# A change to a kernel

A Trainium2 kernel in raw Bass. Each change is traced through the code before it is run; then its result is given, and at the end why.

## The inputs

From the reference program:

~~~python
kernel_name = 'mk_macaron_d4_jaxref_r8_278f67'
~~~

The reference program's inputs, by name, type and shape:

~~~text
L0_attn_x: float32 [1, 2048, 128]
L0_attn_Wq: float32 [128, 1024]
L0_attn_Wk: float32 [128, 256]
L0_attn_Wv: float32 [128, 256]
L0_attn_Wconv: float32 [1536, 4]
L0_attn_Wa: float32 [128, 16]
L0_attn_Walpha: float32 [128, 16]
L0_attn_Wb: float32 [128, 4]
L0_attn_A_log: float32 [16]
L0_attn_dt_bias: float32 [16]
L0_attn_norm_w: float32 [64]
L0_attn_Wo: float32 [1024, 128]
L0_ffn_router_w: float32 [8, 128]
L0_ffn_router_b: float32 [8]
L0_ffn_expert_w: float32 [8, 128, 128]
L0_ffn_expert_b: float32 [8, 128]
L1_attn_W_in: float32 [128, 384]
L1_attn_b_in: float32 [384]
L1_attn_W_out: float32 [128, 128]
L1_attn_b_out: float32 [128]
L1_ffn_rw1: float32 [128, 128]
L1_ffn_rb1: float32 [128]
L1_ffn_rw2: float32 [128, 8]
L1_ffn_rb2: float32 [8]
L1_ffn_we1: float32 [8, 128, 512]
L1_ffn_be1: float32 [8, 512]
L1_ffn_we2: float32 [8, 512, 128]
L1_ffn_be2: float32 [8, 128]
L2_attn_guidance_trajectories: float32 [64, 128]
L2_ffn_router_gate: float32 [8, 128]
L2_ffn_w_gate: float32 [8, 512, 128]
L2_ffn_router_up: float32 [8, 128]
L2_ffn_w_up: float32 [8, 512, 128]
L2_ffn_router_down: float32 [8, 512]
L2_ffn_w_down: float32 [8, 128, 512]
L3_attn_a: float32 [128]
L3_attn_b: float32 [128]
L3_attn_w_out: float32 [128, 128]
L3_attn_b_out: float32 [128]
L3_ffn_router_w: float32 [128, 16]
L3_ffn_wg_r: float32 [16, 128, 32]
L3_ffn_wu_r: float32 [16, 128, 32]
L3_ffn_wd_r: float32 [16, 32, 128]
L3_ffn_wg_s: float32 [2, 128, 64]
L3_ffn_wu_s: float32 [2, 128, 64]
L3_ffn_wd_s: float32 [2, 64, 128]
~~~

## The kernel

This version passes the check below. Parts that the changes do not touch are left out, as marked.

~~~python
import numpy as np
import concourse.bass as bass
from concourse import mybir
from contextlib import ExitStack
F32 = mybir.dt.float32
BF16 = mybir.dt.bfloat16
ACT = mybir.ActivationFunctionType
ALU = mybir.AluOpType
AX = mybir.AxisListType
P = 128
D = 128
T = 2048
TB = 512
NB = T // TB
TPB = TB // P
# ... lines 16 to 20 left out
        self.sem, self.start = sem, LEAD
    def at(self, n):
        return n + (self.start + 1)
class Kit:
    def __init__(self, nc, stack):
        self.nc, self.stack = nc, stack
        self.counters = {n: Counter(stack.enter_context(nc.semaphore(n))) for n in COUNTERS}
# ... lines 28 to 33 stand in the diff
    def counter(self, name):
        return self.counters[name]
    def fresh(self, name):
        self.stage_tensors += 1
        return f"{name}_{self.stage_tensors}"
    def passed(self, counts):
        for name, n in counts.items():
            self.counters[name].start += n
class Carve:
    def __init__(self, region):
        self.region, self.used = region, 0
    def __call__(self, name, shape, dtype=F32):
        n = int(np.prod(shape[1:])) // (1 if dtype == F32 else 2)
# ... lines 47 to 54 left out
class Norm:
    def __init__(self, k, st, xn, left=0, apart=False, variance_bank=1, early=False):
        self.k, self.xn, self.left, self.early = k, xn, left, early
        self.bank1 = k.bank[variance_bank]
        self.square, self.sd = st("ln_square", [P, TB]), st("ln_sd", [P, P])
        self.apart = st("ln_apart", [P, TB]) if apart else None
        self.centred = k.counter("ln_centred")
        self.squared = k.counter("ln_squared")
        self.variance = k.counter("ln_variance")
        self.deviation = k.counter("ln_deviation")
# ... lines 65 to 68 left out
    def passed(self):
        if self.early:
            self.k.passed({"ln_copied": NB})
        self.k.passed({n: NB for n in ("ln_centred", "ln_squared", "ln_variance", "ln_deviation", "ln_inverted", "ln_spread",
                                       "ln_normed")})
    def here(self, n):
        return self.xn[:, bass.ds(n * TB + self.left, TB)]
    def pe_centre(self, pe, n):
        if self.early:
            pe.wait_ge(self.copied.sem, self.copied.at(n - 1))
        else:
            pe.wait_ge(self.normed.sem, self.normed.at(n - 1))
        pe.matmul(self.k.bank[0][:, :], self.k.centre[:, :], self.k.x[:, bass.ts(n, TB)],
                  start=True, stop=True).then_inc(self.centred.sem, 1)
    def act_square(self, act, n):
        act.wait_ge(self.centred.sem, self.centred.at(n))
        act.activation(self.square[:, :], self.k.bank[0][:, :], ACT.Square).then_inc(self.squared.sem, 1)
        copy = act.activation(self.here(n) if self.apart is None else self.apart[:, :], self.k.bank[0][:, :], ACT.Copy)
        if self.early:
            copy.then_inc(self.copied.sem, 1)
    def pe_variance(self, pe, n):
        if self.early:
            pe.wait_ge(self.normed.sem, self.normed.at(n - 1))
        pe.wait_ge(self.squared.sem, self.squared.at(n))
        for j in range(TPB):
            mm = pe.matmul(self.bank1[32 * j:32 * j + 32, 0:P], self.k.mean[:, 0:32], self.square[:, j * P:(j + 1) * P],
                           start=True, stop=True)
        mm.then_inc(self.variance.sem, 1)
    def act_deviation(self, act, n):
        act.wait_ge(self.variance.sem, self.variance.at(n))
        act.activation(self.sd[:, :], self.bank1[:, 0:P], ACT.Sqrt,
                       bias=self.k.ln_eps[:, :]).then_inc(self.deviation.sem, 1)
    def dve_invert(self, dve, n):
        dve.wait_ge(self.deviation.sem, self.deviation.at(n))
        dve.reciprocal(self.sd[:, :], self.sd[:, :]).then_inc(self.inverted.sem, 1)
    def pe_spread(self, pe, n):
        pe.wait_ge(self.inverted.sem, self.inverted.at(n))
        for j in range(TPB):
            mm = pe.matmul(self.bank1[:, j * P:(j + 1) * P], self.k.ident[:, 32 * j:32 * j + 1].to_broadcast([P, P]),
                           self.sd[:, :], start=True, stop=True)
        mm.then_inc(self.spread.sem, 1)
    def dve_norm(self, dve, n, scale=None):
        dve.wait_ge(self.spread.sem, self.spread.at(n))
        here = self.here(n) if self.apart is None else self.xn[:, :]
        centred = here if self.apart is None else self.apart[:, :]
        if scale is None:
            last = dve.tensor_tensor(here, self.bank1[:, :], centred, ALU.mult)
        else:
            last = dve.scalar_tensor_tensor(here, self.bank1[:, :], scale, centred, ALU.mult, ALU.mult)
        last.then_inc(self.normed.sem, 1)
class Route:
    def __init__(self, k, st, name, experts, routers, topk, denominator, rows, bias=None):
        self.k, self.E, self.R, self.topk, self.denominator, self.bias = k, experts, routers, topk, denominator, bias
        self.rows = rows
        W = self.W = experts * routers
        G = self.G = TPB * routers
# ... lines 125 to 127 left out
        self.shift = st(name + "_shift", [P, TPB, W])
        self.expo = st(name + "_expo", [P, TPB, W])
# ... lines 130 to 135 left out
        self.parts = k.parts[name]
# ... lines 137 to 139 left out
    def passed(self):
        self.k.passed({n: NB for n in self.names})
    def act_logits_out(self, act, n):
        act.wait_ge(self.logits.sem, self.logits.at(n))
        src = self.k.bank[1][0:self.W, :]
        if self.bias is None:
            act.activation(self.logT[0:self.W, :], src, ACT.Copy).then_inc(self.logits_out.sem, 1)
        else:
            act.activation(self.logT[0:self.W, :], src, ACT.Identity, bias=self.bias).then_inc(self.logits_out.sem, 1)
# ... lines 149 to 159 left out
    def dve_choose(self, dve, n):
        k, E, G, W, g = self.k, self.E, self.G, self.W, self.by_group
        over_e = lambda t: t.unsqueeze(2).to_broadcast([P, G, E])
        tok, shift, score, chosen, rest = map(g, (self.tok, self.shift, self.score, self.chosen, self.rest))
# ... lines 164 to 169 left out
        dve.tensor_tensor(shift, tok, over_e(self.top[:, :]), ALU.subtract).then_inc(self.shifted.sem, 1)
# ... lines 171 to 191 left out
    def dve_weigh(self, dve, n):
        E, G, W, g = self.E, self.G, self.W, self.by_group
        over_e = lambda t: t.unsqueeze(2).to_broadcast([P, G, E])
        expo, chosen, comb, rest = map(g, (self.expo, self.chosen, self.comb, self.rest))
        dve.drain()
        dve.wait_ge(self.exped.sem, self.exped.at(n))
# ... lines 198 to 204 left out
        total = self.sum[:, 1 if self.denominator == "all" else 0, :]
# ... lines 206 to 234 left out
    for step in range(steps):
        norm_step(0, step)
    for step in range(steps):
# ... lines 238 to 240 left out
        for step in range(steps):
# ... lines 242 to 254 left out
        def _(sp):
            for region, array in loads:
                sp.dma_start(region, array).then_inc(k.loaded, 16)
            k.loads += len(loads)
            sp.wait_ge(k.loaded, 16 * k.loads)
# ... lines 260 to 262 left out
        st = lambda name, shape, dt=F32: s.enter_context(nc.sbuf_tensor(k.fresh(name), shape, dt))
        xn = st("xn", [P, T])
        rows = k.rows
        scaled = st("scaled", [P, 2, TB])
        norm = Norm(k, st, xn, variance_bank=5)
        route = Route(k, st, "route", E, 1, 1, "all", rows, bias=w["router_b"])
        spread, scale, used = (k.counter(x) for x in ("spread", "scaled", "expert_used"))
        y_ready, x_done = k.counter("y_ready"), k.counter("x_done")
        bank_y = k.bank[4]
        block = s.enter_context(nc.Block())
# ... lines 273 to 350 left out
            def add_to_x(n):
                dve.wait_ge(y_ready.sem, y_ready.at(n))
                xb = k.x[:, bass.ts(n, TB)]
                dve.scalar_tensor_tensor(xb, bank_y[:, :], 0.5, xb, ALU.mult, ALU.add).then_inc(x_done.sem, 1)
# ... lines 355 to 361 left out
        st = lambda name, shape, dt=F32: s.enter_context(nc.sbuf_tensor(k.fresh(name), shape, dt))
        xn = st("xn", [P, T])
# ... lines 364 to 366 left out
        weight = st("weight", [P, 2, TB])
        weighted = st("weighted", [P, TB])
        norm = Norm(k, st, xn)
# ... lines 370 to 374 left out
        block = s.enter_context(nc.Block())
# ... lines 376 to 505 left out
        st = lambda name, shape, dt=F32: s.enter_context(nc.sbuf_tensor(k.fresh(name), shape, dt))
        xn = st("xn", [P, T])
# ... lines 508 to 512 left out
        weight = st("weight", [P, 2, TB])
        weighted = st("weighted", [P, TB])
        norm = Norm(k, st, xn)
        route = Route(k, st, "route", E, 2, 2, "chosen", rows)
        down_route = Route(k, st, "down_route", E, 1, 2, "chosen", down_rows)
        spread, scale = k.counter("spread"), k.counter("scaled")
        gate_ready, up_ready, gate_silu, inter_ready = (
            k.counter(x) for x in ("gate_ready", "up_ready", "gate_silu", "inter_ready"))
        down_spread, down_spread_out = k.counter("down_spread"), k.counter("down_spread_out")
        y_ready, x_done = k.counter("y_ready"), k.counter("x_done")
        block = s.enter_context(nc.Block())
# ... lines 524 to 746 left out
def shared_routed_ffn(k, w, loads=()):
    nc, E, C = k.nc, 16, 4
    with ExitStack() as s:
        st = lambda name, shape, dt=F32: s.enter_context(nc.sbuf_tensor(k.fresh(name), shape, dt))
        xn = st("xn", [P, T])
# ... lines 752 to 755 left out
        norm = Norm(k, st, xn, variance_bank=7)
# ... lines 757 to 763 left out
        block = s.enter_context(nc.Block())
# ... lines 765 to 835 left out
        def _(dve):
# ... lines 837 to 862 left out
            def add_to_x(n):
                dve.wait_ge(used.sem, used.at(n * C1 + C))
                xb = k.x[:, bass.ts(n, TB)]
                dve.scalar_tensor_tensor(xb, bank_y[:, :], 0.5, xb, ALU.mult, ALU.add).then_inc(x_done.sem, 1)
# ... lines 867 to 871 left out
def scan_attention(k, w):
    nc = k.nc
    with ExitStack() as s:
        st = Carve(k.big_upper)
# ... lines 876 to 878 left out
        norm = Norm(k, st, driven)
        tanh_done, scanned = k.counter("scan_input"), k.counter("scanned")
        y_ready, x_done = k.counter("y_ready"), k.counter("x_done")
        block = s.enter_context(nc.Block())
        @block.tensor
        def _(pe):
            def project(n):
                pe.wait_ge(scanned.sem, scanned.at(n))
                pe.wait_ge(x_done.sem, x_done.at(n - 1))
                pe.matmul(k.bank[2][:, :], w["w_out"], y[:, bass.ds(n * TB + 1, TB)],
                          start=True, stop=True).then_inc(y_ready.sem, 1)
# ... lines 890 to 899 left out
        def _(act):
            act.activation(decay[:, :], w["a"], ACT.Tanh).then_inc(tanh_done.sem, 1)
            act.preload_act_table_set("sqrt_and_others")
            with act.Fori(0, NB) as n:
                norm.act_square(act, n)
                norm.act_deviation(act, n)
        @block.vector
        def _(dve):
# ... lines 908 to 911 left out
            def scan(n):
                dve.drain()
                dve.tensor_tensor_scan(y[:, bass.ds(n * TB + 1, TB)], decay[:, 0:1].to_broadcast([P, TB]),
                                       driven[:, bass.ts(n, TB)], y[:, bass.ds(n * TB, 1)],
                                       ALU.mult, ALU.add).then_inc(scanned.sem, 1)
            def add_to_x(n):
                dve.wait_ge(y_ready.sem, y_ready.at(n))
                xb = k.x[:, bass.ts(n, TB)]
                dve.scalar_tensor_tensor(xb, k.bank[2][:, :], w["b_out"], xb, ALU.add,
                                         ALU.add).then_inc(x_done.sem, 1)
            with dve.Fori(0, NB - 1) as n:
                norm.dve_invert(dve, n + 1)
                scan(n)
                norm.dve_norm(dve, n + 1, scale=w["b"])
                add_to_x(n)
            scan(NB - 1)
            add_to_x(NB - 1)
# ... lines 929 to 1099 stand in the diff
    GROUPS, KT, QB = HEADS // GH, T // P, NB
    STEPS = GROUPS * QB
    SCALE = HD ** -0.5
    TILES_OF = KT * GH
    PAIRS_OF = 2 * GH * TPB
# ... lines 1105 to 1108 left out
    with ExitStack() as s:
        st = lambda name, shape, dt=F32: s.enter_context(nc.sbuf_tensor(k.fresh(name), shape, dt))
        xn = k.big_tail[:, 0:T]
# ... lines 1112 to 1120 left out
        early = Carve(k.probs[:, :])
        norm = Norm(k, early, xn, early=True)
        parts = early("qk_parts", [P, 2, 2, 3, TB], BF16)
        whole = k.big_low[:, 8192:8192 + 4 * TB].rearrange("p (a t) -> p a t", a=4)
        probs = k.probs[:, :].rearrange("p (b h t) -> p b h t", b=2, h=GH)
# ... lines 1126 to 1154 left out
        with nc.Block() as block:
            @block.sync
            def _(sp):
# ... lines 1158 to 1199 left out
                def spread_inverse(i):
# ... lines 1201 to 1205 left out
                    for h in range(GH):
                        sp.dma_start(by_sum[32 * h:32 * h + HD, :],
                                     inverse_rows[h:h + 1, :].to_broadcast([HD, TB])).then_inc(inverse_back.sem, 16)
# ... lines 1209 to 1235 left out
            def _(pool):
                def split_max(i):
# ... lines 1238 to 1240 left out
                    left = neg_max[:, :]
# ... lines 1242 to 1249 left out
                def values(g):
                    if g > 1:
                        pool.wait_ge(summed.sem, summed.at((g - 1) * QB * KT - 1))
                    bias = w["v_bias"][:, g * 32:(g + 1) * 32].rearrange("p (h d) -> p h d", d=HD)
                    for half in range(2):
                        at = slice(half * KT // 2, (half + 1) * KT // 2)
                        last = pool.tensor_tensor(v_group[g % 2][:, at, :, 0:HD],
                                                  v_all[half][:, :, g * 32:(g + 1) * 32].rearrange("p t (h d) -> p t h d", d=HD),
                                                  bias.unsqueeze(1).to_broadcast([P, KT // 2, GH, HD]), ALU.add)
                    last.then_inc(v_ready.sem, 1)
                def normalise(i):
                    pool.wait_ge(inverse_back.sem, dma(inverse_back, GH * (i + 1)))
                    pool.tensor_tensor(sums[:, i % 2, :], sums[:, i % 2, :], by_sum[:, :], ALU.mult).then_inc(normalised.sem, 1)
# ... lines 1263 to 1344 left out
                def project(i, before):
                    pe.wait_ge(normalised.sem, normalised.at(i))
                    pe.wait_ge(row_max.sem, row_max.at(before))
                    pe.matmul(k.bank[7][:, :], w["out"][:, i // QB * D:(i // QB + 1) * D], sums[:, i % 2, :],
                              start=True, stop=True).then_inc(y_ready.sem, 1)
# ... lines 1350 to 1476 left out
                def add_to_x(i):
                    dve.wait_ge(y_ready.sem, y_ready.at(i))
                    xb = k.x[:, i % QB * TB:(i % QB + 1) * TB]
                    if i // QB < GROUPS - 1:
                        last = dve.tensor_tensor(xb, k.bank[7][:, :], xb, ALU.add)
                    else:
                        last = dve.scalar_tensor_tensor(xb, k.bank[7][:, :], w["out_bias"], xb, ALU.add, ALU.add)
                    last.then_inc(x_done.sem, 1)
# ... lines 1485 to 1514 left out
CH = 128
# ... lines 1516 to 1526 left out
    st = Carve(k.big_high)
    xn = st("xn", [P, 3 + TB])
    norm = Norm(k, st, xn[:, 3:], apart=True)
# ... lines 1530 to 1546 left out
    table = k.gates
    made, copied, haloed, convolved, taps_ready = (
        k.counter(n) for n in ("gka_made", "gka_copied", "gka_haloed", "gka_convolved", "gka_taps_ready"))
# ... lines 1550 to 1762 left out
def run_chunks(k, w, scratch, by_head):
    nc = k.nc
    G, R, HD, PAIRS = 4, 4, 64, 2
    since_rows, step_rows = by_head
    st = Carve(k.big_high)
# ... lines 1768 to 1803 left out
    with nc.Block() as block:
# ... lines 1805 to 1911 left out
            def project(c):
                pe.wait_ge(oT_ready.sem, oT_ready.at(c * 2 + 1))
                for i in range(8):
                    mm = pe.matmul(k.bank[7][:, 0:CH], w["out"][:, i, :], oT[:, i, :], start=(i == 0), stop=(i == 7))
                mm.then_inc(y_ready.sem, 1)
# ... lines 1917 to 1948 left out
        def _(act):
# ... lines 1950 to 1966 left out
            def oT_copies(c):
                act.wait_ge(y_ready.sem, y_ready.at(c - 1))
                for p in range(PAIRS):
                    act.wait_ge(o_turned.sem, o_turned.at(c * 2 + p))
                    act.activation(flat(oT[:, 4 * p:4 * p + 4, :]), k.bank[7 - p][:, :], ACT.Copy,
                                   scale=w["norm_w"]).then_inc(oT_ready.sem, 1)
# ... lines 1973 to 1985 left out
        def _(pool):
# ... lines 1987 to 1997 left out
            def keys_until(c, b):
                pool.wait_ge(kv_ready.sem, kv_ready.at(c))
                pool.wait_ge(decay_made.sem, decay_made.at(c * G + (G - 1)))
# ... lines 2001 to 2033 left out
        def _(dve):
            def scan_decays(c, b, gs):
                dve.wait_ge(steps_here.sem, all_of(steps_here, c))
                dve.wait_ge(kd_ready.sem, kd_ready.at(c * 2 - 3))
                for g in gs:
                    dve.tensor_tensor_scan(flat(decay[b][:, g, :, :]), steps[b][:, g, :], flat(own_step[:, :, :]), 0.0,
                                           ALU.mult, ALU.add).then_inc(decay_made.sem, 1)
# ... lines 2041 to 2050 left out
            def next_x(c, b, u):
                for p in range(PAIRS):
                    dve.wait_ge(u_made.sem, u_made.at(c * 6 + (2 * u + p)))
                    dve.scalar_tensor_tensor(flat(x_new[:, p, :, :]), k.bank[4 + p][:, :], -0.25,
                                             flat(qkv[b][:, 4 * p:4 * p + 4, :]), ALU.mult, ALU.add).then_inc(x_ready.sem, 1)
            def keys_values(c, b, again=True):
# ... lines 2057 to 2061 left out
                for v, col in ((0, 20), (1, 16)):
                    for p in range(PAIRS):
                        last = dve.tensor_tensor(kv[b][:, p, v, :, :], cols[:, v, 2 * p:2 * p + 2, :],
                                                 gates[b][:, col + 2 * p:col + 2 * p + 2].unsqueeze(2).to_broadcast([P, 2, HD]),
                                                 ALU.mult)
                last.then_inc(kv_ready.sem, 1)
            def add_state(c, b):
                for p in range(PAIRS):
# ... lines 2070 to 2072 left out
                    add = k.bank[7 - p][:, :].rearrange("q (r v f) -> q r v f", r=R, v=2)
                    for half, rows in enumerate(halves):
                        dve.tensor_tensor(new[rows, :, half, :], add[rows, :, 0, :], new[rows, :, half, :], ALU.add)
                    dve.tensor_tensor(new[:, :, 2, :], add[:, :, 1, :], new[:, :, 2, :], ALU.add).then_inc(state_ready.sem, 1)
            def variance(c):
# ... lines 2078 to 2087 left out
                dve.tensor_scalar(o_var[:, :, :, :], o_var[:, :, :, :], 1e-6, None, ALU.add).then_inc(var_ready.sem, 1)
            def factor_of_o(c):
# ... lines 2090 to 2093 left out
                for p in range(PAIRS):
                    a = t["alpha"][:, :, 8 * p:8 * p + 8].rearrange("p c (h r) -> p r (c h)", h=2)
                    last = dve.tensor_tensor(o_var[:, p, :, :], o_var[:, p, :, :], a, ALU.mult)
                last.then_inc(factor_ready.sem, 1)
            def add_to_x(c):
                dve.wait_ge(y_ready.sem, y_ready.at(c))
                xb = k.x[:, bass.ts(c, CH)]
                dve.tensor_tensor(xb, k.bank[7][:, 0:CH], xb, ALU.add).then_inc(x_done.sem, 1)
# ... lines 2102 to 2129 left out
            def epilogue():
                variance(NCH - 1)
                factor_of_o(NCH - 1)
                add_to_x(NCH - 1)
            each_chunk(dve, prologue, chunk, epilogue)
    k.passed({"gka_loaded": 16 * NCH, "gka_steps_here": 16 * NCH, "gka_since_here": 32 * NCH, "gka_gates": NCH,
              "gka_decay_made": NCH * G, "gka_turned": NCH, "gka_kv": NCH, "gka_kd": (NCH - 1) * 2,
# ... lines 2137 to 2139 left out
              "gka_o_factor": NCH, "gka_o_scaled": NCH, "gka_o_turned": NCH * 2, "gka_oT": NCH * 2, "gka_y": NCH,
              "gka_x_done": NCH})
ROUTE_STEPS = ("logits", "logits_out", "by_token", "shifted", "exped", "weighed", "turned", "rows")
COUNTERS = (
    ["ln_centred", "ln_copied", "ln_squared", "ln_variance", "ln_deviation", "ln_inverted", "ln_spread", "ln_normed"]
# ... lines 2145 to 2153 stand in the diff
    + ["gka_" + x for x in (
        "made", "copied", "convolved", "kept_0", "kept_1", "kept_2", "kept_3", "silu", "k_squared", "haloed", "taps_ready",
        "z_made", "z_out", "sums_made", "sums_out", "act_step", "dve_step", "steps_turned", "rows_kept",
        "loaded", "steps_here", "since_here", "gates", "decay_made", "turned", "kv", "kd", "scores", "masked",
        "u", "x", "x_since", "x_used", "o_out", "state_decayed", "state_made", "state", "o_var", "o_sd", "o_factor",
        "o_scaled", "o_turned", "oT", "y", "x_done")]
)
# ... lines 2161 to 2166 stand in the diff
    t = lambda x, *axes: np.transpose(x, axes)
    f = np.float32
    eye = np.eye(P, dtype=f)
    def selector(width, groups, of):
        s = np.zeros((3 * width, groups, P), f)
        for part in range(3):
            for e in range(width):
                for grp in range(groups):
                    for m in range(P):
                        if of(grp, m) == e:
                            s[part * width + e, grp, m] = 1
        return np.concatenate([s.reshape(3 * width, groups * P), np.zeros((P - 3 * width, groups * P), f)], 0)
    out = {
        "const": {
            "centre": eye - f(1 / D), "mean": np.full((P, P), 1 / D, f), "ident": eye,
            "ln_eps": np.full((P, 1), LN_EPS, f),
            "descending8": np.tile(np.arange(8, 0, -1, dtype=f)[None], (P, 1)),
            "descending16": np.tile(np.arange(16, 0, -1, dtype=f)[None], (P, 1)),
# ... lines 2185 to 2219 left out
        "A0": {
# ... lines 2221 to 2224 left out
            "norm_w": np.tile(a["L0_attn_norm_w"], 2)[:, None],
            "A_log": np.tile(a["L0_attn_A_log"][None], (P, 1)), "dt_bias": np.tile(a["L0_attn_dt_bias"][None], (P, 1)),
            "one": np.ones((P, 1), f),
            "half": np.repeat(np.eye(2, dtype=f), 64, 0),
        },
        "conv_rows": {
            "taps": np.tile(t(conv_by_tile(a["L0_attn_Wconv"])[2::3], 0, 2, 1).reshape(1, -1), (P, 1)),
        },
        "A1": {
            "qk": a["L1_attn_W_in"][:, 0:256],
            "qk_bias": a["L1_attn_b_in"][0:256].reshape(2, P).T,
            "v": a["L1_attn_W_in"][:, 256:384],
            "v_bias": np.tile(a["L1_attn_b_in"][None, 256:384], (P, 1)),
            "out": np.concatenate([np.concatenate([a["L1_attn_W_out"].reshape(4, 4, 8, D), np.zeros((4, 4, 24, D), f)], 2)
                                   .reshape(4, P, D)[g] for g in range(4)], 1),
# ... lines 2240 to 2250 stand in the diff
def tile_features():
    return np.concatenate([np.arange(64) + 64 * (8 * p + 4 * half + r)
                           for p in range(2) for r in range(4) for half in range(2)])
def conv_by_tile(w):
    return w[np.concatenate([tile_features(), np.arange(1024, 1536)])].reshape(12, P, 4)
def packed(group):
    where, at = {}, 0
# ... lines 2258 to 2260 left out
    whole = np.zeros((P, at), np.float32)
# ... lines 2262 to 2271 left out
def build(nc, dram, where, x_in, x_out, stages=STAGES):
    with ExitStack() as stack:
# ... lines 2274 to 2276 left out
        first = k.sbuf("w_A0_or_L3_A3", [P, max(width["A0"], width["L3"] + width["A3"])])
        k.first = first
# ... lines 2279 to 2297 left out
        k.probs = k.sbuf("probs", [P, 8 * TB])
        k.x = k.sbuf("x", [P, T])
        k.centre, k.mean, k.ident, k.ln_eps = (piece("const", n) for n in ("centre", "mean", "ident", "ln_eps"))
# ... lines 2301 to 2310 left out
        k.parts = {n: k.sbuf(n + "_parts", [P, TPB, P], BF16) for n in k.logT}
# ... lines 2312 to 2318 left out
        with nc.Block() as block:
            @block.sync
            def _(sp):
                for region, array in ((k.x[:, :], x_in), *((resident[g][:, :], dram[g]) for g in ("const", "L0")),
                                      (select, dram["select"])):
                    sp.dma_start(region, array).then_inc(k.loaded, 16)
                for name in k.counters:
                    sp.sem_inc(k.counters[name].sem, LEAD)
                sp.wait_ge(k.loaded, 16 * k.loads)
            @block.gpsimd
            def _(pool):
                for t in (k.rows, k.down_rows, *k.logT.values()):
                    pool.memset(t[:, :], 0.0)
                for t in k.parts.values():
                    pool.memset(t[:, :, :], 0.0)
                pool.drain()
            @block.vector
            def _(dve):
                dve.wait_ge(k.loaded, 16 * k.loads)
                left = piece("L0", "expert_b")
                for part in range(3):
                    dve.tensor_copy(k.expert_b_parts[:, part, :], left)
                    dve.drain()
                    if part < 2:
                        dve.tensor_tensor(bias_rest[:, :], left, k.expert_b_parts[:, part, :], ALU.subtract)
                        dve.drain()
                        left = bias_rest[:, :]
# ... lines 2346 to 2387 left out
            def _(sp):
                sp.dma_start(x_out, k.x[:, :]).then_inc(stored, 16)
                sp.wait_ge(stored, 16)
# ... lines 2391 to 2402 left out
~~~

## The check

Each version is built for the chip and then run in the instruction-level simulator with its race detector on. The run must end, and the outputs must be finite and agree with the reference within bounds. A version can fail by a data race, a semaphore race, a deadlock, NaN or inf, wrong values, a read of memory that it has not written, or a refusal by the build. The simulator fills memory that was never written with NaN and refuses most reads of bytes that still belong to an earlier tile.

## Change 1, to the kernel above

~~~diff
--- before.py
+++ after.py
@@ -28,6 +28,7 @@
         self.stage_tensors = 0
         psum = stack.enter_context(nc.psum_tensor("psum", [P, 8 * TB], F32))
         self.bank = [psum[:, b * TB:(b + 1) * TB] for b in range(8)]
+        self.two_banks = [psum[:, b * TB:(b + 2) * TB] for b in (0, 2, 4, 6)]
         self.row_pair = [psum[:, b * TB:(b + 2) * TB] for b in (0, 6)]
     def sbuf(self, name, shape, dtype=F32):
         return self.stack.enter_context(self.nc.sbuf_tensor(name, shape, dtype))
@@ -929,171 +930,241 @@
     norm.passed()
     k.passed({"scan_input": 1, "scanned": NB, "y_ready": NB, "x_done": NB})
 def window_attention(k, w):
-    nc, G = k.nc, 64
-    H = WIN
+    nc, G, NT = k.nc, 64, T // P
+    V = P + G
     with ExitStack() as s:
         st = Carve(k.big_upper)
-        xn = st("xn", [P, T + 1])
-        diff = st("diff", [P, TB])
-        square = st("square", [P, TB])
-        size = st("size", [P, TB])
-        inv = st("inv", [P, TB])
-        unit = st("unit", [P, TB])
-        unit_size = st("unit_size", [P, TB])
-        direction = st("direction", [P, TB])
-        expo = st("expo", [P, TB])
-        total = st("total", [P, TB])
-        value = st("value", [P, H + T])
-        weight = st("weight", [P, H + T])
-        wsum = st("wsum", [P, TB])
-        early = st("early", [P, 2, WIN, WIN])
-        early_sum = st("early_sum", [P, 2, WIN])
-        gsq = st("gsq", [G, P])
-        gscale = st("gscale", [G, 1])
-        norm = Norm(k, Carve(k.probs), xn, left=1)
-        names = ("win_diff", "win_square", "win_sum", "win_size", "win_unit", "win_weight", "win_dir", "win_dots", "win_exp", "win_mix", "win_value", "win_out", "win_done")
-        (s_diff, s_square, s_sum, s_size, s_unit, s_weight, s_dir, s_dots, s_exp,
-         s_mix, s_value, s_out, s_done) = (k.counter(x) for x in names)
+        xn = st("xn", [P, NT, V])
+        parts = st("parts", [P, NT, V + 1])
+        mixed = st("mixed", [P, NT, V])
+        columns = lambda name: st(name, [P, NT])
+        var, rstd, mag_sq, mag, floor, inv, along, weight, blend, total = (columns(x) for x in (
+            "variance", "rstd", "mag_square", "mag", "mag_floor", "mag_inverse", "dot_scale", "own_scale", "guide_scale", "total"))
+        wsum = columns("weight_sum")
+        junk_st = Carve(k.probs)
+        junk = [junk_st(f"junk_{i}", [P, P]) for i in range(TPB)]
+        guide_turned = junk_st("guide_turned", [P, G])
+        guide_mean = junk_st("guide_mean", [G, 1])
+        guide_size = junk_st("guide_size", [G, 1])
+        guide_unit = junk_st("guide_unit", [G, P])
+        guided = junk_st("guided", [G, NB, TB])
+        names = ("win_guide_size", "win_guide_unit", "win_guide_turned", "win_guide_ready", "win_centred", "win_projected",
+                 "win_deviation", "win_xn", "win_diffed", "win_mag", "win_parts", "win_dot_scale", "win_weight", "win_exp",
+                 "win_values", "win_summed", "win_scaled", "win_mixed", "win_guided", "win_guided_out", "win_out", "win_done")
+        (guide_sized, guide_united, guide_turn, guide_ready, centred, projected, deviation, xn_ready, diffed, mag_ready,
+         parts_ready, scale_ready, weight_ready, exped, values_ready, summed, sum_ready, mixed_ready, guided_made, guided_out,
+         out_ready, done) = (k.counter(x) for x in names)
         block = s.enter_context(nc.Block())
-        @block.gpsimd
-        def _(pool):
-            pool.memset(xn[:, 0:1], 0.0)
-            pool.memset(value[:, 0:H], 0.0)
-            pool.memset(weight[:, 0:H], 0.0)
-            pool.memset(expo[:, :], 0.0)
-            pool.drain().then_inc(s_diff.sem, 1)
+        def two_banks(b, at=0):
+            return k.two_banks[at + b % 2].rearrange("p (t c) -> p t c", t=TPB)
+        def tile(b, t):
+            return b * TPB + t
+        def of(t, b):
+            return t[:, b * TPB:(b + 1) * TPB]
         @block.tensor
         def _(pe):
-            def body(n, nxt):
-                pe.wait_ge(s_square.sem, s_square.at(n))
-                pe.matmul(k.bank[2][:, :], w["ones"], square[:, :], start=True, stop=True).then_inc(s_sum.sem, 1)
-                pe.wait_ge(s_dir.sem, s_dir.at(n))
-                pe.matmul(k.bank[4][0:G, :], w["guideT"], direction[:, :], start=True, stop=True).then_inc(s_dots.sem, 1)
-                pe.wait_ge(s_exp.sem, s_exp.at(n + 1))
-                pe.matmul(k.bank[5][:, :], w["ones"], expo[:, :], start=True, stop=True)
-                pe.matmul(k.bank[6][:, :], w["guide"], expo[:, :], start=True, stop=True).then_inc(s_mix.sem, 1)
-                if nxt:
-                    norm.pe_centre(pe, n + 1)
-                    norm.pe_variance(pe, n + 1)
-                pe.wait_ge(s_value.sem, s_value.at(n))
-                for sh in range(WIN):
-                    mm = pe.matmul(k.bank[7][:, :], w["ramp"][:, sh * P:(sh + 1) * P],
-                                   value[:, bass.ds(n * TB + (H - sh), TB)],
-                                   start=(sh == 0), stop=(sh == WIN - 1))
-                mm.then_inc(s_out.sem, 1)
-                if nxt:
-                    norm.pe_spread(pe, n + 1)
-            norm.pe_centre(pe, 0)
-            norm.pe_variance(pe, 0)
-            norm.pe_spread(pe, 0)
-            with pe.Fori(0, NB - 1) as n:
-                body(n, True)
-            body(NB - 1, False)
+            def centre(b):
+                pe.wait_ge(xn_ready.sem, xn_ready.at(b - 2))
+                for t in range(TPB):
+                    mm = pe.matmul(two_banks(b)[:, t, 0:P], k.x[:, tile(b, t) * P:(tile(b, t) + 1) * P], k.centre[:, :],
+                                   start=True, stop=True)
+                mm.then_inc(centred.sem, 1)
+            def project(b):
+                if b == 0:
+                    pe.wait_ge(guide_ready.sem, guide_ready.at(0))
+                for t in range(TPB):
+                    mm = pe.matmul(two_banks(b)[:, t, P:V], k.x[:, tile(b, t) * P:(tile(b, t) + 1) * P], guide_turned[:, :],
+                                   start=True, stop=True)
+                mm.then_inc(projected.sem, 1)
+            def differ(b):
+                pe.wait_ge(xn_ready.sem, xn_ready.at(b))
+                pe.wait_ge(parts_ready.sem, parts_ready.at(b - 2))
+                pe.wait_ge(mag_ready.sem, mag_ready.at(b - 2))
+                for t in range(TPB):
+                    i = tile(b, t)
+                    mm = pe.matmul(two_banks(b, 2)[:, t, 0:V], w["step"], xn[:, i, :], start=True, stop=(i == 0))
+                    if i > 0:
+                        mm = pe.matmul(two_banks(b, 2)[:, t, 0:V], w["step_over"], xn[:, i - 1, :], start=False, stop=True)
+                mm.then_inc(diffed.sem, 1)
+            def window_sums(b):
+                pe.wait_ge(values_ready.sem, values_ready.at(b))
+                if b > 1:
+                    pe.wait_ge(mixed_ready.sem, mixed_ready.at(b - 2))
+                for t in range(TPB):
+                    i = tile(b, t)
+                    mm = pe.matmul(two_banks(b)[:, t, 0:V + 1], w["band_first"] if i == 0 else w["band"], parts[:, i, :],
+                                   start=True, stop=(i == 0))
+                    if i > 0:
+                        mm = pe.matmul(two_banks(b)[:, t, 0:V + 1], w["band_over"], parts[:, i - 1, :], start=False, stop=True)
+                mm.then_inc(summed.sem, 1)
+            def turn(b):
+                pe.wait_ge(mixed_ready.sem, mixed_ready.at(b))
+                pe.wait_ge(guided_out.sem, guided_out.at(b - 2))
+                pe.wait_ge(done.sem, done.at(b - 2))
+                for t in range(TPB):
+                    mm = pe.matmul(k.bank[5 + b % 2 * 2][0:G, t * P:(t + 1) * P], mixed[:, tile(b, t), P:V], k.ident[:, :],
+                                   start=True, stop=True)
+                mm.then_inc(guided_made.sem, 1)
+                for t in range(TPB):
+                    pe.matmul(k.bank[4 + b % 2 * 2][:, t * P:(t + 1) * P], mixed[:, tile(b, t), 0:P], k.ident[:, :],
+                              start=True, stop=False)
+            def add_guide(b):
+                pe.wait_ge(guided_out.sem, guided_out.at(b))
+                pe.matmul(k.bank[4 + b % 2 * 2][:, :], w["guide_rows"], guided[:, b, :],
+                          start=False, stop=True).then_inc(out_ready.sem, 1)
+            centre(0)
+            centre(1)
+            pe.wait_ge(guide_united.sem, guide_united.at(0))
+            pe.matmul(k.bank[4][:, 0:G], guide_unit[:, :], k.ident[0:G, 0:G], start=True, stop=True).then_inc(guide_turn.sem, 1)
+            project(0)
+            project(1)
+            for b in range(NB):
+                if b + 2 < NB:
+                    centre(b + 2)
+                differ(b)
+                if b + 2 < NB:
+                    project(b + 2)
+            pe.wait_ge(mag_ready.sem, mag_ready.at(NB - 1))
+            pe.wait_ge(parts_ready.sem, parts_ready.at(NB - 1))
+            window_sums(0)
+            for b in range(NB):
+                if b + 1 < NB:
+                    window_sums(b + 1)
+                turn(b)
+                add_guide(b)
         @block.scalar
         def _(act):
-            act.activation(gsq[:, :], w["guide_rows"], ACT.Square, accum_out=gscale[:, :])
+            act.activation(guide_unit[:, :], w["guide_rows"], ACT.Square, accum_out=guide_size[:, :])
             act.drain()
-            act.activation(gscale[:, :], gscale[:, :], ACT.Sqrt)
-            act.drain().then_inc(s_exp.sem, 1)
-            def body(n, nxt):
-                act.wait_ge(s_diff.sem, s_diff.at(n + 1))
-                act.activation(square[:, :], diff[:, :], ACT.Square).then_inc(s_square.sem, 1)
-                act.wait_ge(s_sum.sem, s_sum.at(n))
-                act.activation(size[:, :], k.bank[2][:, :], ACT.Sqrt).then_inc(s_size.sem, 1)
+            act.activation(guide_size[:, :], guide_size[:, :], ACT.Sqrt).then_inc(guide_sized.sem, 1)
+            def deviate(b):
+                act.wait_ge(centred.sem, centred.at(b))
+                for t in range(TPB):
+                    i = tile(b, t)
+                    act.activation(junk[t][:, :], two_banks(b)[:, t, 0:P], ACT.Square, accum_out=var[:, i:i + 1])
                 act.drain()
-                act.activation(weight[:, bass.ds(n * TB + H, TB)], size[:, :], ACT.Tanh, scale=2.0).then_inc(s_weight.sem, 1)
-                act.wait_ge(s_dots.sem, s_dots.at(n))
-                act.activation(expo[0:G, :], k.bank[4][0:G, :], ACT.Exp, scale=gscale[:, :]).then_inc(s_exp.sem, 1)
-                if nxt:
-                    norm.act_square(act, n + 1)
-                    norm.act_deviation(act, n + 1)
-            norm.act_square(act, 0)
-            norm.act_deviation(act, 0)
-            with act.Fori(0, NB - 1) as n:
-                body(n, True)
-            body(NB - 1, False)
+                act.activation(of(rstd, b), of(var, b), ACT.Sqrt, scale=1.0 / D, bias=k.ln_eps[:, :]).then_inc(deviation.sem, 1)
+            def magnitude(b):
+                act.wait_ge(diffed.sem, diffed.at(b))
+                for t in range(TPB):
+                    i = tile(b, t)
+                    act.activation(junk[t][:, :], two_banks(b, 2)[:, t, 0:P], ACT.Square, accum_out=mag_sq[:, i:i + 1])
+                act.drain()
+                act.activation(of(mag, b), of(mag_sq, b), ACT.Sqrt).then_inc(mag_ready.sem, 1)
+            def exponentials(b):
+                for t in range(TPB):
+                    i = tile(b, t)
+                    last = act.activation(parts[:, i, P:V], parts[:, i, P:V], ACT.Exp, scale=along[:, i:i + 1],
+                                          accum_out=total[:, i:i + 1])
+                last.then_inc(exped.sem, 1)
+            def mix(b):
+                act.wait_ge(sum_ready.sem, sum_ready.at(b))
+                for t in range(TPB):
+                    i = tile(b, t)
+                    last = act.activation(mixed[:, i, :], two_banks(b)[:, t, 0:V], ACT.Copy, scale=wsum[:, i:i + 1])
+                last.then_inc(mixed_ready.sem, 1)
+            def guide_out(b):
+                act.wait_ge(guided_made.sem, guided_made.at(b))
+                act.activation(guided[:, b, :], k.bank[5 + b % 2 * 2][0:G, :], ACT.Copy).then_inc(guided_out.sem, 1)
+            deviate(0)
+            deviate(1)
+            for b in range(NB):
+                if b + 2 < NB:
+                    deviate(b + 2)
+                magnitude(b)
+            act.drain()
+            act.activation(parts[:, :, V:V + 1].rearrange("p t o -> p (t o)"), mag[:, :], ACT.Tanh, scale=2.0).then_inc(weight_ready.sem, 1)
+            act.wait_ge(scale_ready.sem, scale_ready.at(0))
+            for b in range(NB):
+                exponentials(b)
+            mix(0)
+            for b in range(NB):
+                if b + 1 < NB:
+                    mix(b + 1)
+                guide_out(b)
         @block.vector
         def _(dve):
-            dve.wait_ge(s_exp.sem, s_exp.at(0))
-            dve.wait_ge(s_diff.sem, s_diff.at(0))
-            dve.tensor_scalar(gscale[:, :], gscale[:, :], 1e-8, None, ALU.max)
-            dve.drain()
-            dve.reciprocal(gscale[:, :], gscale[:, :])
-            dve.drain()
-            dve.tensor_scalar(gscale[:, :], gscale[:, :], 2.0, None, ALU.mult)
-            dve.drain()
-            def body(n, first, nxt):
-                here = bass.ds(n * TB + H, TB)
+            dve.tensor_reduce(guide_mean[:, :], w["guide_rows"], AX.X, ALU.add)
+            dve.drain()
+            dve.tensor_scalar(guide_mean[:, :], guide_mean[:, :], -1.0 / D, None, ALU.mult)
+            dve.wait_ge(guide_sized.sem, guide_sized.at(0))
+            dve.tensor_scalar(guide_size[:, :], guide_size[:, :], 1e-8, None, ALU.max)
+            dve.drain()
+            dve.reciprocal(guide_size[:, :], guide_size[:, :])
+            dve.drain()
+            dve.tensor_scalar(guide_size[:, :], guide_size[:, :], 2.0, None, ALU.mult)
+            dve.drain()
+            dve.tensor_scalar(guide_unit[:, :], w["guide_rows"], guide_mean[:, :], guide_size[:, :],
+                              ALU.add, ALU.mult).then_inc(guide_united.sem, 1)
+            def normalise(b):
+                dve.wait_ge(deviation.sem, deviation.at(b))
+                dve.reciprocal(of(rstd, b), of(rstd, b))
                 dve.drain()
-                dve.tensor_tensor(diff[:, :], xn[:, bass.ds(n * TB + 1, TB)], xn[:, bass.ds(n * TB, TB)],
-                                  ALU.subtract).then_inc(s_diff.sem, 1)
-                dve.wait_ge(s_size.sem, s_size.at(n))
-                dve.tensor_scalar(inv[:, :], size[:, :], 1e-6, None, ALU.max)
+                dve.wait_ge(projected.sem, projected.at(b))
+                for t in range(TPB):
+                    i = tile(b, t)
+                    last = dve.tensor_scalar(xn[:, i, :], two_banks(b)[:, t, 0:V], rstd[:, i:i + 1], None, ALU.mult)
+                last.then_inc(xn_ready.sem, 1)
+            def keep_parts(b):
+                dve.wait_ge(diffed.sem, diffed.at(b))
+                dve.tensor_copy(parts[:, b * TPB:(b + 1) * TPB, 0:V], two_banks(b, 2)[:, :, 0:V]).then_inc(parts_ready.sem, 1)
+            def values(b):
+                for t in range(TPB):
+                    i = tile(b, t)
+                    dve.tensor_scalar(parts[:, i, 0:P], parts[:, i, 0:P], weight[:, i:i + 1], None, ALU.mult)
+                dve.wait_ge(exped.sem, exped.at(b))
+                dve.reciprocal(of(total, b), of(total, b))
                 dve.drain()
-                dve.reciprocal(inv[:, :], inv[:, :])
+                dve.scalar_tensor_tensor(of(blend, b), of(total, b), 0.4, parts[:, b * TPB:(b + 1) * TPB, V], ALU.mult, ALU.mult)
                 dve.drain()
-                dve.scalar_tensor_tensor(inv[:, :], size[:, :], 1e-6, inv[:, :], ALU.is_gt, ALU.mult)
+                for t in range(TPB):
+                    i = tile(b, t)
+                    last = dve.tensor_scalar(parts[:, i, P:V], parts[:, i, P:V], blend[:, i:i + 1], None, ALU.mult)
+                last.then_inc(values_ready.sem, 1)
+            def invert_sums(b):
+                dve.wait_ge(summed.sem, summed.at(b))
+                dve.tensor_scalar(of(wsum, b), two_banks(b)[:, :, V], 1e-8, None, ALU.max)
                 dve.drain()
-                dve.tensor_tensor(unit[:, :], diff[:, :], inv[:, :], ALU.mult)
-                dve.tensor_tensor(unit_size[:, :], size[:, :], inv[:, :], ALU.mult)
-                dve.drain()
-                dve.tensor_scalar(unit_size[:, :], unit_size[:, :], 1e-8, None, ALU.max)
-                dve.drain()
-                dve.reciprocal(unit_size[:, :], unit_size[:, :])
-                dve.drain()
-                dve.tensor_tensor(direction[:, :], unit[:, :], unit_size[:, :], ALU.mult).then_inc(s_dir.sem, 1)
-                dve.wait_ge(s_weight.sem, s_weight.at(n))
-                dve.tensor_scalar(wsum[:, :], weight[:, here], float(ramp(WIN - 1, WIN)), None, ALU.mult)
-                for sh in range(1, WIN):
-                    dve.drain()
-                    dve.scalar_tensor_tensor(wsum[:, :], weight[:, bass.ds(n * TB + (H - sh), TB)],
-                                             float(ramp(WIN - 1 - sh, WIN)), wsum[:, :], ALU.mult, ALU.add)
-                dve.tensor_scalar(unit[:, :], unit[:, :], 0.6, None, ALU.mult)
-                dve.drain()
-                dve.wait_ge(s_mix.sem, s_mix.at(n))
-                dve.reciprocal(total[:, :], k.bank[5][:, :])
-                dve.drain()
-                dve.tensor_tensor(total[:, :], k.bank[6][:, :], total[:, :], ALU.mult)
-                dve.drain()
-                dve.scalar_tensor_tensor(total[:, :], total[:, :], 0.4, unit[:, :], ALU.mult, ALU.add)
-                dve.drain()
-                dve.tensor_tensor(value[:, here], total[:, :], weight[:, here], ALU.mult).then_inc(s_value.sem, 1)
-                dve.tensor_scalar(wsum[:, :], wsum[:, :], 1e-8, None, ALU.max)
-                dve.drain()
-                dve.reciprocal(wsum[:, :], wsum[:, :])
-                if nxt:
-                    norm.dve_invert(dve, n + 1)
-                dve.drain()
-                dve.wait_ge(s_out.sem, s_out.at(n))
-                dve.tensor_tensor(diff[:, :], k.bank[7][:, :], wsum[:, :], ALU.mult)
-                dve.drain()
-                if first:
-                    table = w["first"].rearrange("p (a b) -> p a b", b=WIN)
-                    for j, t in enumerate((value, weight)):
-                        dve.tensor_tensor(early[:, j, :, :], t[:, H:H + WIN].unsqueeze(1).to_broadcast([P, WIN, WIN]),
-                                          table, ALU.mult)
-                    dve.drain()
-                    dve.tensor_reduce(early_sum[:, :, :].rearrange("p j a -> p (j a)"),
-                                      early[:, :, :, :].rearrange("p j a b -> p (j a) b"), AX.X, ALU.add)
-                    dve.drain()
-                    dve.tensor_scalar(early_sum[:, 1, :], early_sum[:, 1, :], 1e-8, None, ALU.max)
-                    dve.drain()
-                    dve.reciprocal(early_sum[:, 1, :], early_sum[:, 1, :])
-                    dve.drain()
-                    dve.tensor_tensor(diff[:, 0:WIN], early_sum[:, 0, :], early_sum[:, 1, :], ALU.mult)
-                    dve.drain()
-                xb = k.x[:, bass.ts(n, TB)]
-                dve.tensor_tensor(xb, xb, diff[:, :], ALU.add).then_inc(s_done.sem, 1)
-                if nxt:
-                    norm.dve_norm(dve, n + 1)
-            norm.dve_invert(dve, 0)
-            norm.dve_norm(dve, 0)
-            body(0, True, True)
-            with dve.Fori(1, NB - 1) as n:
-                body(n, False, True)
-            body(NB - 1, False, False)
-    norm.passed()
-    k.passed({x: NB + (x in ("win_diff", "win_exp")) for x in names})
+                dve.reciprocal(of(wsum, b), of(wsum, b)).then_inc(sum_ready.sem, 1)
+            def add_to_x(b):
+                dve.wait_ge(out_ready.sem, out_ready.at(b))
+                xb = k.x[:, b * TB:(b + 1) * TB]
+                dve.tensor_tensor(xb, k.bank[4 + b % 2 * 2][:, :], xb, ALU.add).then_inc(done.sem, 1)
+            dve.wait_ge(guide_turn.sem, guide_turn.at(0))
+            dve.tensor_copy(guide_turned[:, :], k.bank[4][:, 0:G]).then_inc(guide_ready.sem, 1)
+            normalise(0)
+            normalise(1)
+            for b in range(NB):
+                keep_parts(b)
+                if b + 2 < NB:
+                    normalise(b + 2)
+            dve.wait_ge(mag_ready.sem, mag_ready.at(NB - 1))
+            dve.tensor_scalar(floor[:, :], mag[:, :], 1e-6, None, ALU.max)
+            dve.drain()
+            dve.reciprocal(floor[:, :], floor[:, :])
+            dve.drain()
+            dve.scalar_tensor_tensor(inv[:, :], mag[:, :], 1e-6, floor[:, :], ALU.is_gt, ALU.mult)
+            dve.drain()
+            dve.tensor_tensor(along[:, :], mag[:, :], inv[:, :], ALU.mult)
+            dve.drain()
+            dve.tensor_scalar(along[:, :], along[:, :], 1e-8, None, ALU.max)
+            dve.drain()
+            dve.reciprocal(along[:, :], along[:, :])
+            dve.drain()
+            dve.tensor_tensor(along[:, :], along[:, :], inv[:, :], ALU.mult).then_inc(scale_ready.sem, 1)
+            dve.wait_ge(weight_ready.sem, weight_ready.at(0))
+            dve.scalar_tensor_tensor(weight[:, :], inv[:, :], 0.6, parts[:, :, V], ALU.mult, ALU.mult)
+            dve.drain()
+            for b in range(NB):
+                values(b)
+                if b > 1:
+                    invert_sums(b - 2)
+            invert_sums(NB - 2)
+            invert_sums(NB - 1)
+            for b in range(NB):
+                add_to_x(b)
+    once = ("win_guide_size", "win_guide_unit", "win_guide_turned", "win_guide_ready", "win_dot_scale", "win_weight")
+    k.passed({x: 1 if x in once else NB for x in names})
 def softmax_attention(k, w, scratch):
     nc = k.nc
     HEADS, HD, GH = 16, 8, 4
@@ -2145,9 +2216,9 @@
     + [f"{r}_{x}" for r in ("route", "down_route", "wide_route") for x in ROUTE_STEPS]
     + ["spread", "spread_out", "scaled", "expert_used", "y_ready", "x_done", "router_pre", "router_hidden",
        "hidden_pre", "hidden_done", "gate_ready", "up_ready", "gate_silu", "inter_ready", "down_spread",
-       "down_spread_out", "scan_input", "scanned", "win_diff", "win_square", "win_sum", "win_size", "win_unit",
-       "win_weight", "win_dir", "win_dots", "win_exp", "win_mix", "win_value", "win_out",
-       "win_done", "qk_pre", "qk_out", "qk_split", "qk_kept_0", "qk_kept_1", "operands_loaded_0", "operands_loaded_1", "rows_loaded_0", "rows_loaded_1",
+       "down_spread_out", "scan_input", "scanned", "win_guide_size", "win_guide_unit", "win_guide_turned", "win_guide_ready", "win_centred",
+       "win_projected", "win_deviation", "win_xn", "win_diffed", "win_mag", "win_parts", "win_dot_scale", "win_weight", "win_exp",
+       "win_values", "win_summed", "win_scaled", "win_mixed", "win_guided", "win_guided_out", "win_out", "win_done", "qk_pre", "qk_out", "qk_split", "qk_kept_0", "qk_kept_1", "operands_loaded_0", "operands_loaded_1", "rows_loaded_0", "rows_loaded_1",
        "max_loaded", "sums_dealt", "sums_inverted", "inverse_back",
             "row_scores", "row_max", "max_split", "max_turned", "max_out", "scores", "exponentials", "summed",
             "sums_out", "normalised", "v_pre", "v_out", "v_ready", "ones_made", "inverse_kept", "neg_made"]
@@ -2161,6 +2232,8 @@
 WIN = 8
 def ramp(j, w):
     return 0.1 + 0.9 * j / (w - 1) if w > 1 else 0.1
+def band_weight(shift):
+    return ramp(WIN - 1 - shift, WIN) if 0 <= shift < WIN else 0.0
 def first_weight(p, m):
     return ramp(m - 1, p) if 1 <= m <= p else 0.0
 def pieces(**a):
@@ -2240,11 +2313,12 @@
             "out_bias": a["L1_attn_b_out"][:, None],
         },
         "A2": {
-            "guide": np.concatenate([a["L2_attn_guidance_trajectories"], np.zeros((P - 64, D), f)], 0),
-            "guide_rows": a["L2_attn_guidance_trajectories"], "guideT": a["L2_attn_guidance_trajectories"].T,
-            "ones": np.ones((P, P), f),
-            "ramp": np.concatenate([eye * f(ramp(WIN - 1 - s, WIN)) for s in range(WIN)], 1),
-            "first": np.tile(np.array([[first_weight(p, m) for m in range(WIN)] for p in range(WIN)], f).reshape(1, -1), (P, 1)),
+            "guide_rows": a["L2_attn_guidance_trajectories"],
+            "step": eye - np.eye(P, k=1, dtype=f), "step_over": -np.eye(P, k=1 - P, dtype=f),
+            "band": np.array([[band_weight(t - j) for t in range(P)] for j in range(P)], f),
+            "band_over": np.array([[band_weight(t + P - j) for t in range(P)] for j in range(P)], f),
+            "band_first": np.array([[first_weight(t, j) if t < WIN else band_weight(t - j) for t in range(P)]
+                                    for j in range(P)], f),
         },
     }
     return out
~~~

### Trace

1. Diff in order.
 - `two_banks` adds four 1024-column views of PSUM: banks 0-1, 2-3, 4-5, 6-7.
 - `window_attention` is rewritten token-major. `xn`, `parts`, `mixed` and columns go in `k.big_upper`; `junk` and the guide buffers go in `k.probs`. Semaphores become 22 `win_*` counters.
 - COUNTERS gets the new names.
 - `band_weight` is added.
 - The "A2" weights become `guide_rows`, `step`, `step_over`, `band`, `band_over`, `band_first`.

2. PSUM shapes. `rearrange("p (t c) -> p t c", t=TPB)` gives four blocks of 256 columns, two to a bank. V = 192 and V+1 = 193, so no output crosses a bank. `two_banks(b)` is banks 0-1 for even b and 2-3 for odd. `two_banks(b, 2)` is 4-5 or 6-7. Bounds close.

3. Space. In `k.probs`: 4·128 + 64 + 1 + 1 + 128 + 2048 = 2754 columns of 4096. In `big_upper`: 3072 + 3088 + 3072 + 11·16 = 9408. The old list there came to about 11,500, so the need shrinks.

4. Guide preparation. ACT squares `guide_rows` into `guide_unit` with `accum_out=guide_size`, drains, takes Sqrt and increments `guide_sized`. DVE waits on that before touching `guide_size` and before overwriting `guide_unit`, and drains between dependent steps. PE waits `guide_united`, writes `bank[4][:, 0:G]`, and DVE copies it to `guide_turned` after `guide_turn`. `project(0)` waits `guide_ready`. `differ(0)` rewrites bank 4 later on the same PE queue, after that copy. Every guide byte has a writer before its reader.

5. First pipeline. `centre(0)` waits `xn_ready.at(-2)`, which is start - 1 and already met. `centre(2)` waits `xn_ready.at(0)`: `normalise(0)` has waited for `deviation(0)` and read banks 0-1, so both readers are done. `differ(2)` waits parts 0 and mag 0, the two readers of banks 4-5. For b = 3 the same holds with banks 2-3 and 6-7. Data overwrite closes.

6. Are readers of one bank kept apart? `deviate(0)` waits only `centred` and reads columns 0:P of banks 0-1, while `project(0)` waits only `guide_ready` and writes columns P:V there. Nothing orders the pair. `project(2)` likewise follows `differ(0)` without waiting for `deviation(2)`. `magnitude(b)` on ACT and `keep_parts(b)` on DVE both start at `diffed(b)` and read the same two banks. The bytes written and read in the first pair are disjoint, so no value is torn in memory terms. But the Trainium skill's PSUM page says two engines in the same bank and quadrant at once collide, even at different columns and even read against read. This is a real suspicion of B; whether the simulator's detector counts by bank is not shown.

7. Second phase. `window_sums(0)` waits for the last mag, the last parts, and `values_ready(0)`. `values` itself waits `exped`, so the exponentials in `parts[:, i, P:V]` are finished; column V comes from the Tanh, and DVE waits `weight_ready` before using it. `parts[:, i-1, :]` for i = 4 belongs to b = 0, already ready. Each pair of `band` and `band_over` matmuls starts and finishes before the next t starts in that bank, so a later start does not harm it.

8. Deadlock? PE order: sums 0, sums 1, turn 0, guide 0, sums 2, turn 1, guide 1, sums 3, turn 2. Sums 2 needs `mixed(0)`; sums 3 needs `mixed(1)`. ACT order is mix 0, mix 1, out 0, mix 2, out 1, mix 3, out 2, out 3. DVE inverts sums 0 after values 2, sums 1 after values 3, then 2 and 3, then adds. `turn(2)` waits `done(0)`, which follows `invert_sums(3)`, which needs sums 3, issued before `turn(2)`. No cycle. Totals: the six `once` counters rise by 1 and the other sixteen by 4, matching `k.passed`.

9. `turn(b)` by hand, b = 0. Bank 5 gets four transposes, each start and stop: complete outputs with nothing added later. Bank 4 gets four matmuls, `k.bank[4 + b % 2 * 2][:, t * P:(t + 1) * P]`, each with `start=True, stop=False`. Then `add_guide(0)` runs one matmul over all 512 columns with `start=False, stop=True`. Do the four column blocks still hold their written bits at that point?

10. The PSUM page says a first matmul clears the bits of the whole 2 KiB bank over its quadrants, not merely the columns it writes. Bank 4 is 512 fp32, exactly one region, and each output covers all 128 partitions.
 - t=0: clear all, set 0:128.
 - t=1: clear all, so 0:128 is clear again; set 128:256.
 - t=2: clear all; set 256:384.
 - t=3: clear all; set 384:512.
 
 Data of the first three blocks survives, but with bits clear. The guide matmul then overwrites columns 0:384 and adds only on 384:512.

11. Does anything restore the first 384 columns? `add_to_x(b)` reads `k.bank[4 + b % 2 * 2][:, :]` straight after `out_ready` and adds it to `k.x`. Nothing re-adds `mixed[:, tile, 0:P]`. For b = 1 the same happens in bank 6, for b = 2 in bank 4 and for b = 3 in bank 6. So in every block, three tiles out of four lose the 0.6-weighted direction part. The values remain finite. The loss covers 1536 of 2048 tokens.

12. Remaining places. `xn[i-1]` is omitted for i = 0 in `differ`, giving the old zero row. `band_first` handles the first eight tokens through column V as well. `add_to_x(b)` reads bank 4 or 6 while `turn(b+1)` uses the other pair, and `turn(b+2)` waits `done(b)`. `guided` is written per b before use. Operands look legal: matmul output goes to PSUM, and each DVE op takes at most one PSUM tensor.

13. Weighing. The lost accumulation in steps 10 and 11 is met on every schedule and, by the PSUM page, yields wrong numbers with no error. The shared-bank accesses of step 6 would be met earlier if the detector counts whole banks, so B is the rival. The forecast is wrong values.

Verdict before the run: it gives wrong values (chance of passing: 8 in 100).

### Result

The version failed with a data race.

~~~text
PsumBankConflict: PSUM bank conflict (core 0): PE WRITE(psum) and the earlier Activation READ(psum) both use PSUM bank 0, partitions 0-31, and nothing orders them: the earlier instruction is Activation instruction #1874 and engine PE is only synchronized with Activation instructions through #1872.
Prior Instruction I-18250 : ACT Activation out=[dt.float32@probs_set+128:[[4096, 128], [1, 128]], dt.float32@big_set+21733:[[24576, 128], [1, 1]]] in=[dt.float32@psum_set+256:[[4096, 128], [1, 128]], 0, 1, 0] func=ActivationFunctionType.Square 
Current Instruction I-18083 :  PE Matmult wait:S[win_guide_ready]>=5 out=[dt.float32@psum_set+128:[[4096, 128], [1, 64]]] in=[dt.float32@probs_set+512:[[4096, 128], [1, 64]], dt.float32@x_set:[[2048, 128], [1, 128]]] start_tensor_calc=True stop_tensor_calc=True tile_size=(128, 128) tile_position=(0, 0) 
~~~

## Trying a fix

Step 6 found this. Activation #1874 is `deviate(0)` at t=1, reading column 256; PE's `project(0)` writes column 128, after only `guide_ready`. The patch also orders the `magnitude`/`keep_parts` reads that step 6 names and cures the cleared bits of step 10.

~~~diff
--- before.py
+++ after.py
@@ -971,4 +971,5 @@
                 mm.then_inc(centred.sem, 1)
             def project(b):
+                pe.wait_ge(deviation.sem, deviation.at(b))
                 if b == 0:
                     pe.wait_ge(guide_ready.sem, guide_ready.at(0))
@@ -1008,5 +1009,5 @@
                 for t in range(TPB):
                     pe.matmul(k.bank[4 + b % 2 * 2][:, t * P:(t + 1) * P], mixed[:, tile(b, t), 0:P], k.ident[:, :],
-                              start=True, stop=False)
+                              start=(t == 0), stop=False)
             def add_guide(b):
                 pe.wait_ge(guided_out.sem, guided_out.at(b))
@@ -1108,4 +1109,5 @@
             def keep_parts(b):
                 dve.wait_ge(diffed.sem, diffed.at(b))
+                dve.wait_ge(mag_ready.sem, mag_ready.at(b))
                 dve.tensor_copy(parts[:, b * TPB:(b + 1) * TPB, 0:V], two_banks(b, 2)[:, :, 0:V]).then_inc(parts_ready.sem, 1)
             def values(b):
~~~

`project(b)` now follows all Square reads of its banks, and `keep_parts(b)` follows those of `magnitude(b)`. Neither wait closes a cycle: `deviate(b + 2)` needs only `centre(b + 2)`, issued earlier, and `magnitude(b)` needs nothing from `keep_parts(b)`. No count changes. In `turn`, one clear per bank leaves all four blocks set for the guide matmul. The remaining risk is a numeric bound or an access not reached before, which weighs little. Chance of passing: 86 in 100.

The patched version passed the check.

The run confirms that the patched version passes, though it was not run on a chip. The wait on `deviation` cures the reported conflict; the wait on `mag_ready` and `start=(t == 0)` were not tested alone, so this run proves neither of them needed. Given up is the overlap of `project(b)` with `deviate(b)` and of `keep_parts(b)` with `magnitude(b)`. The `diffed` wait left in `keep_parts` is now redundant, because `mag_ready` follows it. The printed lines show no other place to mend.

## Why change 1 failed

The deciding rule, in the message and on the Trainium skill's PSUM page, counts bank and 32-partition quadrant, not bytes. The wait on `guide_ready` reaches back through DVE to `guide_sized`, which ACT raises before `deviate(0)` begins. Before the change, `pe_spread` wrote the bank that ACT had read only after `inverted`, which follows `deviation`.

A chip would be harmed if the two overlap in time: by the PSUM page, a TensorE write against a ScalarE read in one bank and quadrant raises `PSUM_COLLISION`, and colliding reads mostly return wrong data.

The trace in hindsight. Step 6 found the exact pair, then left it open with "whether the simulator's detector counts by bank is not shown". The message now shows that it does. Step 13 repeated the doubt and ranked a later fault above it, so its forecast of wrong values missed the data race. The conflict comes in the first pipeline, while `turn` runs only in the second phase.

Steps 9 to 11 hold by the PSUM page. Their result was not seen, since the race ended the first run, and the patched version no longer has the fault: only the matmul of t=0 clears the bank in `turn`. The counts in steps 3 and 8 recount correctly.

To carry over. When a change lets a second engine work in other columns of a PSUM bank, check that something orders each pair of accesses that two different engines make to one bank and quadrant. Disjoint columns do not close the question, by the PSUM page and this message.
